# A change to a kernel

A Trainium2 kernel in raw Bass. Each change is traced through the code before it is run; then its result is given, and at the end why.

## The kernel

This version passes the check below. Parts that the changes do not touch are left out, as marked.

~~~python
from contextlib import ExitStack
import concourse.bass as bass
import numpy as np
from concourse import mybir
ALU = mybir.AluOpType
ACT = mybir.ActivationFunctionType
AX_X = mybir.AxisListType.X
F32 = mybir.dt.float32
I32 = mybir.dt.int32
BF16 = mybir.dt.bfloat16
P = 128
S = 64
V = 32
D = S + 3 * V
TILE_NODES = 125
BLOCKS = 17
CAP = BLOCKS * P
REC = 8
COUNT_COLS = 4
COUNT_BUFS = 4
EPS = 1e-5
RAW, DIST, VR, RS = 0, D, 2 * D, 2 * D + V
FEAT = RS + 3 * S
HALF = 2 * D
SS = S * S
KV = 2 * V
MIX = V * KV
VV = V * V
QC = VV // P
ROUND = 1024
R0, R1 = SS // ROUND, MIX // ROUND
RS_ALL = R0 + R1
USES = R0 + 3 * R1
def used(r):
    return r + 1 if r < R0 else R0 + 3 * (r + 1 - R0)
class Named:
    pass
def layer_scales(layer):
    i3 = 1.0 / np.sqrt(3.0)
    if layer == 0:
        m, f0, f1 = 1.0 / np.sqrt(S + V), 1.0 / np.sqrt(S * S + V * V), 1.0 / np.sqrt(2 * S * V)
        return dict(m_ss=m, m_vv=i3 * m, m_sv=m, m_vs=m, l_s=S ** -0.5, l_v=V ** -0.5,
                    u_ss=f0, u_vv=i3 * f0, u_sv=f1, u_vs=f1)
    return dict(m_ss=S ** -0.5, m_vv=i3 * V ** -0.5, m_sv=S ** -0.5, m_vs=V ** -0.5,
                l_s=S ** -0.5, l_v=V ** -0.5, u_ss=1.0 / S, u_vv=i3 / V,
                u_sv=(S * V) ** -0.5, u_vs=(S * V) ** -0.5)
def build(nc, x, src, dst, attr, weights, out, tiles=None):
    N = x.shape[0]
    E = src.shape[0]
    NT = N // TILE_NODES
    assert NT * TILE_NODES == N and NT % 2 == 0
    COLS = -(-E // P)
    LAST = E - (P - 1) * COLS
    GROUP = COUNT_COLS * COUNT_BUFS
    STEPS = -(-COLS // GROUP)
    W = STEPS * GROUP
    SPILL0 = NT * CAP
    SLOTS = SPILL0 + COLS * P
    FILL = next(k for k in range(256, 0, -1) if SLOTS // P % k == 0)
    FILLS = SLOTS // P // FILL
    assert FILLS * FILL * P == SLOTS and 0 < LAST <= COLS and (COUNT_COLS + 1) * NT <= 512
    TRASH = N
    tiles = tiles or NT
    slots = nc.dram_tensor("slots", [SLOTS, REC], F32).ap()
    x_mid = nc.dram_tensor("x_mid", [N, D], F32).ap()
    ZROWS = -(-(N + P) // P) * P
    spill_sums = nc.dram_tensor("spill_sums", [ZROWS, FEAT], F32).ap()
    with ExitStack() as whole:
        def sb(name, shape, dt=F32, ctx=whole):
            return ctx.enter_context(nc.sbuf_tensor(name, shape, dt))
        def sem(name):
            return whole.enter_context(nc.semaphore(name))
        def bank(name, n=1):
            return whole.enter_context(nc.psum_tensor(name, [P, 512 * n], F32))
# ... lines 75 to 77 left out
        small_ps = bank("small_ps")
        VRT = slice(2 * D, 2 * D + TILE_NODES)
        ident = sb("ident", [P, P])
        after = sb("after", [P, P])
        ones_f = sb("ones_f", [P, P])
        node_iota_i = sb("node_iota_i", [P, TILE_NODES], I32)
        node_iota = sb("node_iota", [P, TILE_NODES])
# ... lines 85 to 118 left out
        so.after = sb("after_bf", [P, P], BF16, early)
        so.ones = sb("ones_bf", [P, P], BF16, early)
        so.onehot = sb("bucket_onehot", [P, 2, COUNT_COLS + 1, NT], BF16, early)
        so.pick = sb("pick", [P, 2, COUNT_COLS, NT], F32, early)
        so.before = sb("before", [P, 2, NT], F32, early)
# ... lines 124 to 128 left out
        recs = [sb(f"recs{b}", [P, BLOCKS, REC]) for b in range(2)]
        feat = [sb(f"feat{b}", [P, BLOCKS, FEAT]) for b in range(2)]
        onehot = [sb(f"onehot{b}", [P, BLOCKS, TILE_NODES]) for b in range(2)]
# ... lines 132 to 138 left out
        q3 = sb("q3", [P, 3 * VV])
        ys_t = sb("ys_t", [P, TILE_NODES])
        v_t = sb("v_t", [3 * V, TILE_NODES])
        work = sb("work", [P, 3 * ROUND])
        q = sb("q", [P, V * V])
        q_t = sb("q_t", [P, V * V // P, TILE_NODES])
        upd = sb("upd", [P, D])
        lin = sb("lin", [P, D])
# ... lines 147 to 149 left out
        res = [sb(f"res{b}", [P, D]) for b in range(2)]
        spill_in = [sb(f"spill_in{b}", [P, FEAT]) for b in range(2)]
# ... lines 152 to 158 left out
        hot, counted, ranking, ranked, packed = sem("hot"), sem("counted"), sem("ranking"), sem("ranked"), sem("packed")
# ... lines 160 to 163 left out
        HM = TILE_NODES
        def layer_sems(layer):
            s = {}
            for n in ("hot", "vr_mul", "vr", "scaled", "edges_done", "z_out", "turned", "turned_out", "agg",
                      "y_out", "y_turned", "y_turned_out", "prods", "prods_used", "upd", "q_mul", "q_add",
                      "q_ready", "q_turned", "q_turned_out", "lin", "lin_out", "h_part", "h_ready", "squares",
                      "deviation", "inverse", "normed",
                      "sp_rec", "sp_x", "sp_link", "sp_diag", "sp_keys", "sp_feat", "sp_sum", "sp_idx",
                      "sp_old", "sp_new", "sp_put", "sp_zero", "sp_zeroed", "sp_done"):
                s[n] = sem(f"{n}_l{layer}")
            for n in ("rec_in", "gathered", "x_in", "stored", "spill_in"):
                s[n] = [sem(f"{n}{b}_l{layer}") for b in range(2)]
            return s
        LS = [layer_sems(layer) for layer in range(2)]
        block = whole.enter_context(nc.Block())
        def sweep(eng, step):
            step(0, 0, 0, True, False)
            step(1, 0, 1, True, True)
            step(2, 1, 0, True, True)
            with eng.Fori(1, tiles // 2 - 1) as i:
                step(2 * i + 1, i, 1, True, True)
                step(2 * i + 2, i + 1, 0, True, True)
            step(tiles - 1, tiles // 2 - 1, 1, True, True)
            step(tiles, tiles // 2, 0, False, True)
        def at_least(t, n):
            return not isinstance(t, int) or t >= n
        @block.sync
        def _(sp):
            sp.wait_ge(padded, 3)
            for to, frm, w in ((so.src_i, src, 1), (so.dst_i, dst, 1), (so.attr, attr, 4)):
                full = (P - 1) * COLS * w
                sp.dma_start(to[0:P - 1, 0:COLS * w], frm[0:full].rearrange("(p c) -> p c", p=P - 1)).then_inc(edges_in, 16)
                sp.dma_start(to[P - 1:P, 0:LAST * w], frm[full:E * w].rearrange("(p c) -> p c", p=1)).then_inc(edges_in, 16)
            sp.wait_ge(empty_made, 2)
            slots_v = slots.rearrange("(p k) c -> p (k c)", p=P)
# ... lines 199 to 216 left out
            for layer in range(2):
                s = LS[layer]
                table, to = (x, x_mid) if layer == 0 else (x_mid, out)
                if layer == 1:
                    for b in range(2):
                        sp.wait_ge(LS[0]["stored"][b], 16 * (tiles // 2))
                with sp.If(n_spill > 0):
                    sp.wait_ge(s["sp_zero"], 1)
# ... lines 225 to 230 left out
                    with sp.Fori(0, n_spill) as k:
                        sp.wait_ge(s["sp_put"], k * 16)
                        sp.dma_start(spill_rec[:, :], slots[bass.ds(k * P + SPILL0, P), :]).then_inc(s["sp_rec"], 16)
                sp.wait_ge(s["sp_done"], 1)
                def step(t, half, b, edges, nodes, s=s, table=table, to=to):
                    if edges:
                        if at_least(t, 2):
                            sp.wait_ge(s["edges_done"], t - 1)
                        sp.dma_start(recs[b][:, :, :], slots[bass.ds(t * CAP, CAP), :].rearrange("(p k) c -> p k c", k=BLOCKS)
                                     ).then_inc(s["rec_in"][b], 16)
                        with sp.If(n_spill > 0):
                            sp.dma_start(spill_in[b][0:HM, :], spill_sums[bass.ds(t * HM, HM), :]).then_inc(s["spill_in"][b], 16)
                    if at_least(t, 3):
                        sp.wait_ge(s["normed"], t - 2)
                        sp.dma_start(to[bass.ds((t - 3) * HM, HM), :], res[1 - b][0:HM, :]).then_inc(s["stored"][1 - b], 16)
                    if edges:
                        if at_least(t, 2):
                            sp.wait_ge(s["h_ready"], t - 1)
                            sp.wait_ge(s["q_mul"], t - 1)
                        sp.dma_start(xt[b][0:HM, :], table[bass.ds(t * HM, HM), :]).then_inc(s["x_in"][b], 16)
                sweep(sp, step)
                for t in (tiles - 2, tiles - 1):
                    sp.wait_ge(s["normed"], t + 1)
                    sp.dma_start(to[t * HM:(t + 1) * HM, :], res[t % 2][0:HM, :]).then_inc(s["stored"][t % 2], 16)
            for b in range(2):
                sp.wait_ge(LS[1]["stored"][b], 16 * (tiles // 2))
        @block.gpsimd
        def _(g):
# ... lines 259 to 272 left out
            def carry():
                g.sem_inc(dma_go, 1)
# ... lines 275 to 290 left out
            for layer in range(2):
# ... lines 292 to 295 left out
                        g.wait_ge(LS[0]["stored"][b], 16 * (tiles // 2))
# ... lines 297 to 316 left out
                def gather(half, b, free, s=s, table=table):
                    if free is not None:
                        g.wait_ge(s["edges_done"], free)
                    g.wait_ge(s["rec_in"][b], 16 * half + 16)
                    carry()
                    for k in range(BLOCKS):
                        g.indirect_dma_start(out=feat[b][:, k, RAW:RAW + D], out_offset=None, in_=table[:, :],
                                             in_offset=bass.IndirectOffsetOnAxis(ap=recs[b][:, k, 0:1].bitcast(I32), axis=0)
                                             ).then_inc(s["gathered"][b], 16)
                def vector_products(n, nb, nh, s=s):
                    g.wait_ge(s["x_in"][nb], 16 * nh + 16)
                    g.wait_ge(s["y_out"], 4 * n + 4)
                    g.wait_ge(s["q_ready"], n)
                    g.tensor_tensor(q3[0:HM, :].rearrange("p (i u v) -> p i u v", i=3, u=V),
                                    xt[nb][0:HM, S:D].rearrange("p (u i) -> p i u", i=3).unsqueeze(3).broadcast_to([HM, 3, V, V]),
                                    yv[nb][0:HM, :, 0:V].unsqueeze(2).broadcast_to([HM, 3, V, V]), ALU.mult).then_inc(s["q_mul"], 1)
                gather(0, 0, None)
                gather(0, 1, None)
                with g.Fori(1, tiles // 2) as i:
                    vector_products(2 * i - 2, 0, i - 1)
                    gather(i, 0, 2 * i - 1)
                    vector_products(2 * i - 1, 1, i - 1)
                    gather(i, 1, 2 * i)
                vector_products(tiles - 2, 0, tiles // 2 - 1)
                vector_products(tiles - 1, 1, tiles // 2 - 1)
        @block.vector
        def _(ve):
            ve.memset(so.empty[:, :, :], 0.0).then_inc(empty_made, 1)
# ... lines 345 to 362 left out
            def chain(ins):
                nonlocal n
                n += 1
                ins.then_inc(keyed, 1)
                ve.wait_ge(keyed, n)
# ... lines 368 to 392 left out
                    def link(ins):
                        nonlocal m
                        m += 1
                        ins.then_inc(ranking, 1)
                        ve.wait_ge(ranking, 10 * c + m)
# ... lines 398 to 430 left out
            for layer in range(2):
                s = LS[layer]
                SPILL_LINKS = 16
                with ve.If(n_spill > 0):
                    if layer == 1:
                        ve.wait_ge(LS[0]["edges_done"], tiles)
# ... lines 437 to 439 left out
                    with ve.Fori(0, n_spill) as k:
                        m = 0
                        def link(ins, s=s, k=k):
                            nonlocal m
                            m += 1
                            ins.then_inc(s["sp_link"], 1)
                            ve.wait_ge(s["sp_link"], SPILL_LINKS * k + m)
# ... lines 447 to 475 left out
                        ve.wait_ge(s["sp_old"], 16 * k + 16)
                        ve.tensor_tensor(spill_rows[:, 0:HALF], spill_rows[:, 0:HALF], sum_lo[:, 0:HALF], ALU.add).then_inc(s["sp_new"], 1)
                        ve.tensor_tensor(spill_rows[:, HALF:FEAT], spill_rows[:, HALF:FEAT], sum_hi[:, 0:FEAT - HALF], ALU.add).then_inc(s["sp_new"], 1)
                ve.wait_ge(s["sp_done"], 1)
                def step(t, half, b, edges, nodes, s=s):
                    if edges:
                        ve.wait_ge(s["rec_in"][b], 16 * half + 16)
                        if at_least(t, 2):
                            ve.wait_ge(s["edges_done"], t - 1)
                        ve.tensor_tensor(onehot[b][:, :, :], recs[b][:, :, 1:2].broadcast_to([P, BLOCKS, HM]),
                                         node_iota[:, :].unsqueeze(1).broadcast_to([P, BLOCKS, HM]), ALU.is_equal).then_inc(s["hot"], 1)
                        ve.wait_ge(s["gathered"][b], 16 * BLOCKS * half + 16 * BLOCKS)
                        if at_least(t, 2):
                            ve.wait_ge(s["upd"], RS_ALL * (t - 1))
                        elif at_least(t, 1):
                            ve.wait_ge(s["vr"], t)
                        vr = work[:, 0:BLOCKS * 3 * V].rearrange("p (k u i) -> p k u i", u=V, i=3)
                        ve.tensor_tensor(vr, feat[b][:, :, S:D].rearrange("p k (u i) -> p k u i", i=3),
                                         recs[b][:, :, 2:5].unsqueeze(2).broadcast_to([P, BLOCKS, V, 3]), ALU.mult).then_inc(s["vr_mul"], 1)
                        ve.wait_ge(s["vr_mul"], t + 1)
                        ve.tensor_reduce(feat[b][:, :, VR:VR + V], vr, AX_X, ALU.add).then_inc(s["vr"], 1)
                    if not nodes:
                        return
                    n, nb, nh = t - 1, 1 - b, (half if b == 1 else half - 1)
                    X = xt[nb][0:HM, :]
                    ve.wait_ge(s["x_in"][nb], 16 * nh + 16)
                    ve.wait_ge(s["q_mul"], n + 1)
                    ve.wait_ge(s["q_turned"], 2 * n)
                    ve.tensor_tensor(q[0:HM, :], q3[0:HM, 0:VV], q3[0:HM, VV:2 * VV], ALU.add).then_inc(s["q_add"], 1)
                    ve.wait_ge(s["q_add"], n + 1)
                    ve.tensor_tensor(q[0:HM, :], q[0:HM, :], q3[0:HM, 2 * VV:3 * VV], ALU.add).then_inc(s["q_ready"], 1)
                    if at_least(t, 2):
                        normalise(t - 2, half - 1, b, s)
                    if edges:
                        ve.wait_ge(s["vr"], t + 1)
                    else:
                        ve.wait_ge(s["upd"], RS_ALL * n)
                    ve.wait_ge(s["h_part"], 3 * n)
                    ve.wait_ge(s["y_out"], 4 * n + 4)
                    for r in range(R0):
                        ve.wait_ge(s["prods"], RS_ALL * n + r + 1)
                        if r >= 2:
                            ve.wait_ge(s["upd"], RS_ALL * n + r - 1)
                        wk = work[0:HM, ROUND * (r % 2):ROUND * (r % 2) + ROUND].rearrange("p (w u) -> p w u", u=S)
                        ve.tensor_tensor(wk, prods_ps[r % 2][0:HM, :].rearrange("p (w u) -> p w u", u=S),
                                         X[:, 0:S].unsqueeze(1).broadcast_to([HM, ROUND // S, S]), ALU.mult).then_inc(s["prods_used"], 1)
                        ve.wait_ge(s["prods_used"], USES * n + used(r))
                        ve.tensor_reduce(upd[0:HM, ROUND // S * r:ROUND // S * (r + 1)], wk, AX_X, ALU.add).then_inc(s["upd"], 1)
                    wk = work[0:HM, :].rearrange("p (i w k) -> p i w k", i=3, k=KV)
                    upd1 = upd[0:HM, S:D].rearrange("p (w i) -> p i w", i=3)
                    for r in range(R0, R0 + R1):
                        ve.wait_ge(s["prods"], RS_ALL * n + r + 1)
                        ve.wait_ge(s["upd"], RS_ALL * n + r)
                        for i in range(3):
                            ve.tensor_tensor(wk[:, i, :, :], prods_ps[r % 2][0:HM, :].rearrange("p (w k) -> p w k", k=KV),
                                             yv[nb][0:HM, i, :].unsqueeze(1).broadcast_to([HM, ROUND // KV, KV]), ALU.mult).then_inc(s["prods_used"], 1)
                        ve.wait_ge(s["prods_used"], USES * n + used(r))
                        w0 = ROUND // KV * (r - R0)
                        ve.tensor_reduce(upd1[:, :, w0:w0 + ROUND // KV], wk, AX_X, ALU.add).then_inc(s["upd"], 1)
                    ve.wait_ge(s["lin_out"], 2 * n + 2)
                    ve.wait_ge(s["normed"], n)
                    ve.scalar_tensor_tensor(h[0:HM, :], X, 2.0, lin[0:HM, :], ALU.mult, ALU.add).then_inc(s["h_part"], 1)
                    ve.wait_ge(s["upd"], RS_ALL * n + RS_ALL)
                    ve.wait_ge(s["h_part"], 3 * n + 1)
                    ve.tensor_tensor(h[0:HM, :], h[0:HM, :], upd[0:HM, :], ALU.add).then_inc(s["h_part"], 1)
                    ve.wait_ge(s["h_part"], 3 * n + 2)
                    ve.tensor_reduce(stats[0:HM, 0:1], h[0:HM, :], AX_X, ALU.add).then_inc(s["h_part"], 1)
                    ve.wait_ge(s["h_part"], 3 * n + 3)
                    ve.tensor_scalar(stats[0:HM, 1:2], stats[0:HM, 0:1], -1.0 / D, None, ALU.mult).then_inc(s["h_ready"], 1)
                def normalise(n, half, b, s):
                    ve.wait_ge(s["deviation"], n + 1)
                    ve.wait_ge(s["stored"][b], 16 * half)
                    ve.reciprocal(stats[0:HM, 4:5], stats[0:HM, 3:4]).then_inc(s["inverse"], 1)
                    ve.wait_ge(s["inverse"], n + 1)
                    ve.tensor_scalar(res[b][0:HM, :], h[0:HM, :], stats[0:HM, 1:2], stats[0:HM, 4:5], ALU.add, ALU.mult
                                     ).then_inc(s["normed"], 1)
                sweep(ve, step)
                normalise(tiles - 1, tiles // 2 - 1, 1, s)
        @block.tensor
        def _(te):
            te.wait_ge(iotas, 9)
            te.wait_ge(consts, 1)
            with te.Fori(0, STEPS) as i:
                for b in range(COUNT_BUFS):
                    te.wait_ge(hot, COUNT_BUFS * i + b + 1)
                    cnt = (sum_lo, sum_hi)[b % 2][:, 0:(COUNT_COLS + 1) * NT]
                    hots = so.onehot[:, b % 2, :, :].rearrange("p j b -> p (j b)")
# ... lines 563 to 572 left out
            for layer in range(2):
# ... lines 574 to 583 left out
                def sum_edges(t, half, b, ks, s=s):
                    for k in ks:
                        if k == 0:
                            te.wait_ge(s["hot"], t + 1)
                            te.wait_ge(s["vr"], t + 1)
                        te.wait_ge(s["scaled"], BLOCKS * t + k + 1)
                        lhs = onehot[b][:, k, :]
                        te.matmul(sum_lo[0:HM, 0:HALF], lhs, feat[b][:, k, 0:HALF], start=(k == 0), stop=(k == BLOCKS - 1))
                        mm = te.matmul(sum_hi[0:HM, 0:FEAT - HALF], lhs, feat[b][:, k, HALF:FEAT], start=(k == 0), stop=(k == BLOCKS - 1))
                        if k == 0:
                            with te.If(n_spill > 0):
                                te.wait_ge(s["spill_in"][b], 16 * half + 16)
                                te.matmul(sum_lo[0:HM, 0:HALF], ident[0:HM, 0:HM], spill_in[b][0:HM, 0:HALF], start=False, stop=False)
                                te.matmul(sum_hi[0:HM, 0:FEAT - HALF], ident[0:HM, 0:HM], spill_in[b][0:HM, HALF:FEAT], start=False, stop=False)
                        if k == BLOCKS - 1:
                            mm.then_inc(s["edges_done"], 1)
                def step(t, half, b, edges, nodes, s=s, w=w):
                    cuts = [range(0, 6), range(6, 10), range(10, 14), range(14, BLOCKS)]
                    if not nodes:
                        for ks in cuts:
                            sum_edges(t, half, b, ks)
                        return
                    n = t - 1
                    nb = 1 - b
                    idn = ident[0:HM, 0:HM]
                    def turn_q(part):
                        for c in range(QC // 2):
                            mm = te.transpose(turn_ps[:, HM * c:HM * c + HM], q[0:HM, P * (c + part * QC // 2):P * (c + part * QC // 2 + 1)], idn)
                        mm.then_inc(s["q_turned"], 1)
                    def bilinear(r):
                        if r >= 2:
                            te.wait_ge(s["prods_used"], USES * n + used(r - 2))
                        elif at_least(n, 1) and at_least(t, 2):
                            te.wait_ge(s["prods_used"], USES * n - USES + used(r + RS_ALL - 2))
                        for hh in range(2):
                            c = ROUND * r + 512 * hh
                            rows = slice(S, P) if c < SS else slice(0, P)
                            mm = te.matmul(prods_ps[r % 2][0:HM, 512 * hh:512 * hh + 512], ys_t[rows, :], w.bil[rows, c:c + 512],
                                           start=True, stop=True)
                        mm.then_inc(s["prods"], 1)
                    te.wait_ge(s["z_out"], 4 * n + 4)
                    te.wait_ge(s["q_turned_out"], 2 * n)
                    for c in range(4):
                        te.transpose(turn_ps[:, HM * c:HM * c + HM], sums[0:HM, P * c:P * c + P], idn)
                    te.wait_ge(s["lin_out"], 2 * n)
                    te.transpose(small_ps[0:V, VRT], sums[0:HM, 4 * P:FEAT], idn).then_inc(s["turned"], 1)
                    te.wait_ge(s["turned_out"], 2 * n + 2)
                    te.matmul(small_ps[0:HM, D:D + S], sums_t[:, 0:HM], w.msg0[:, :], start=True, stop=False)
                    te.matmul(small_ps[0:HM, D:D + S], vr_t[:, :], w.msg_vr[:, :], start=False, stop=True)
                    for i in range(3):
                        mm = te.matmul(small_ps[0:HM, D + S + V * i:D + S + V * i + V], sums_t[:, HM * (i + 1):HM * (i + 2)], w.msg1[:, :],
                                       start=True, stop=True)
                    mm.then_inc(s["agg"], 1)
                    te.wait_ge(s["y_out"], 4 * n + 4)
                    te.transpose(turn_ps[:, 0:HM], ys[nb][0:HM, :], idn)
                    te.transpose(turn_ps[0:3 * V, HM:2 * HM], yx[nb][0:HM, :], idn).then_inc(s["y_turned"], 1)
                    te.wait_ge(s["y_turned_out"], 2 * n + 2)
                    bilinear(0)
                    bilinear(1)
                    te.wait_ge(s["q_ready"], n + 1)
                    turn_q(0)
                    if edges:
                        sum_edges(t, half, b, cuts[0])
                    bilinear(2)
                    if edges:
                        sum_edges(t, half, b, cuts[1])
                    bilinear(3)
                    te.wait_ge(s["q_turned_out"], 2 * n + 1)
                    turn_q(1)
                    if edges:
                        sum_edges(t, half, b, cuts[2])
                    bilinear(4)
                    te.wait_ge(s["q_turned_out"], 2 * n + 2)
                    te.matmul(small_ps[0:HM, S:D], v_t[:, :], w.lin1[:, :], start=True, stop=True)
                    te.matmul(small_ps[0:HM, 0:S], ys_t[:, :], w.lin0[:, :], start=True, stop=False)
                    for c in range(QC):
                        mm = te.matmul(small_ps[0:HM, 0:S], q_t[:, c, :], w.vv[:, c, :], start=False, stop=(c == QC - 1))
                    mm.then_inc(s["lin"], 1)
                    bilinear(5)
                    if edges:
                        sum_edges(t, half, b, cuts[3])
                sweep(te, step)
        @block.scalar
        def _(ac):
            ac.wait_ge(keys_ready, 1)
            with ac.Fori(0, STEPS) as i:
                for b in range(COUNT_BUFS):
                    o = (COUNT_BUFS * i + b) * COUNT_COLS
                    cols = bass.ds(o, COUNT_COLS)
                    ac.wait_ge(scattered[b], 16 * COUNT_COLS * i)
                    ac.copy(so.rec[:, b, :, 0:1].bitcast(I32), so.dst_i[:, cols].unsqueeze(2)).then_inc(packed, 1)
                    ac.copy(so.rec[:, b, :, 1:2], so.local[:, cols].unsqueeze(2)).then_inc(packed, 1)
                    ac.copy(so.rec[:, b, :, 2:6], so.attr[:, bass.ds(o * 4, COUNT_COLS * 4)].rearrange("p (j f) -> p j f", f=4)
                            ).then_inc(packed, 1)
                    ac.copy(so.rec[:, b, :, 6:7], so.src[:, cols].unsqueeze(2)).then_inc(packed, 1)
            for layer in range(2):
                s = LS[layer]
                def deviation(n, s=s):
                    ac.wait_ge(s["h_ready"], n + 1)
                    ac.activation(sq[0:HM, :], h[0:HM, :], ACT.Square, bias=stats[0:HM, 1:2], accum_out=stats[0:HM, 2:3]).then_inc(s["squares"], 1)
                    ac.wait_ge(s["squares"], n + 1)
                    ac.activation(stats[0:HM, 3:4], stats[0:HM, 2:3], ACT.Sqrt, bias=eps_col[0:HM, :], scale=1.0 / D).then_inc(s["deviation"], 1)
                def scale_edges(t, half, b, ks, s=s):
                    for k in ks:
                        if k == 0:
                            ac.wait_ge(s["gathered"][b], 16 * BLOCKS * half + 16 * BLOCKS)
                        f = feat[b][:, k, :]
                        ac.activation(f[:, DIST:DIST + D], f[:, RAW:RAW + D], ACT.Copy, scale=recs[b][:, k, 5:6])
                        for i in range(3):
                            last = ac.activation(f[:, RS + S * i:RS + S * i + S], f[:, RAW:RAW + S], ACT.Copy, scale=recs[b][:, k, 2 + i:3 + i])
                        last.then_inc(s["scaled"], 1)
                def step(t, half, b, edges, nodes, s=s):
                    cuts = [range(0, 6), range(6, 12), range(12, BLOCKS)]
                    if not nodes:
                        for ks in cuts:
                            scale_edges(t, half, b, ks)
                        return
                    n, nb, nh = t - 1, 1 - b, (half if b == 1 else half - 1)
                    ac.wait_ge(s["x_in"][nb], 16 * nh + 16)
                    if at_least(t, 3):
                        ac.wait_ge(s["y_turned"], n - 1)
                        ac.wait_ge(s["prods_used"], USES * (n - 1))
                        ac.wait_ge(s["q_mul"], n - 1)
                    xv = xt[nb][0:HM, S:D].rearrange("p (u i) -> p i u", i=3)
                    ac.copy(ys[nb][0:HM, 0:S], xt[nb][0:HM, 0:S]).then_inc(s["y_out"], 1)
                    ac.copy(yx[nb][0:HM, :].rearrange("p (i u) -> p i u", i=3), xv)
                    ac.copy(yv[nb][0:HM, :, V:KV], xv).then_inc(s["y_out"], 1)
                    ac.wait_ge(s["edges_done"], n + 1)
                    lo = sum_lo[0:HM, 0:HALF].rearrange("p (c f) -> p c f", c=2)
                    groups = sums[0:HM, P:4 * P].rearrange("p (i f) -> p i f", i=3)
                    ac.copy(sums[0:HM, 0:P].rearrange("p (c f) -> p c f", c=2), lo[:, :, 0:S]).then_inc(s["z_out"], 1)
                    ac.copy(groups[:, :, S:P].rearrange("p i (c u) -> p i c u", c=2),
                            lo[:, :, S:D].rearrange("p c (u i) -> p i c u", i=3)).then_inc(s["z_out"], 1)
                    ac.copy(groups[:, :, 0:S], sum_hi[0:HM, V:V + 3 * S].rearrange("p (i f) -> p i f", i=3)).then_inc(s["z_out"], 1)
                    ac.copy(sums[0:HM, 4 * P:FEAT], sum_hi[0:HM, 0:V]).then_inc(s["z_out"], 1)
                    ac.wait_ge(s["turned"], n + 1)
                    ac.copy(sums_t[:, :], turn_ps[:, 0:4 * HM]).then_inc(s["turned_out"], 1)
                    ac.copy(vr_t[:, :], small_ps[0:V, VRT]).then_inc(s["turned_out"], 1)
                    ac.wait_ge(s["agg"], n + 1)
                    ac.copy(ys[nb][0:HM, S:2 * S], small_ps[0:HM, D:D + S]).then_inc(s["y_out"], 1)
                    ac.copy(yv[nb][0:HM, :, 0:V], small_ps[0:HM, D + S:2 * D].rearrange("p (i u) -> p i u", i=3)).then_inc(s["y_out"], 1)
                    ac.wait_ge(s["y_turned"], n + 1)
                    ac.copy(ys_t[:, :], turn_ps[:, 0:HM]).then_inc(s["y_turned_out"], 1)
                    ac.copy(v_t[:, :], turn_ps[0:3 * V, HM:2 * HM]).then_inc(s["y_turned_out"], 1)
                    if at_least(t, 2):
                        deviation(t - 2)
                    for part in range(2):
                        if edges:
                            scale_edges(t, half, b, cuts[part])
                        ac.wait_ge(s["q_turned"], 2 * n + part + 1)
                        ac.copy(q_t[:, QC // 2 * part:QC // 2 * (part + 1), :], turn_ps[:, 0:QC // 2 * HM].rearrange("p (c n) -> p c n", n=HM)
                                ).then_inc(s["q_turned_out"], 1)
                    if edges:
                        scale_edges(t, half, b, cuts[2])
                    ac.wait_ge(s["lin"], n + 1)
                    ac.wait_ge(s["h_part"], 3 * n)
                    ac.copy(lin[0:HM, 0:S], small_ps[0:HM, 0:S]).then_inc(s["lin_out"], 1)
                    ac.copy(lin[0:HM, S:D].rearrange("p (u i) -> p u i", i=3),
                            small_ps[0:HM, S:D].rearrange("p (i u) -> p u i", i=3)).then_inc(s["lin_out"], 1)
                sweep(ac, step)
                deviation(tiles - 1)
_WEIGHTS = {
    "m_ss": ("L0_gnn_wm000", "L1_gnn_Wm_ss"), "m_vv": ("L0_gnn_wm110", "L1_gnn_Wm_vv"),
    "m_sv": ("L0_gnn_wm011", "L1_gnn_Wm_sv"), "m_vs": ("L0_gnn_wm101", "L1_gnn_Wm_vs"),
# ... lines 748 to 752 left out
def laid_out(name, a):
    if name in ("u_ss", "u_vs"):
        a = a.transpose(1, 2, 0)
        return np.ascontiguousarray(a.reshape(S, SS) if name == "u_ss" else a)
    if name == "u_sv":
        return np.ascontiguousarray(a.transpose(0, 2, 1))
    if name == "u_vv":
        return np.ascontiguousarray(a.reshape(V * V, S))
    return np.ascontiguousarray(a.reshape(-1, a.shape[-1]))
def kernel(**inputs):
# ... lines 763 to 766 left out
    def given(name, a):
        arrays[name] = a
        return nc.dram_tensor(name, a.shape, mybir.dt.from_np(a.dtype), kind="ExternalInput").ap()
# ... lines 770 to 775 left out
    out = nc.dram_tensor("out", inputs["x"].shape, F32, kind="ExternalOutput").ap()
# ... lines 777 to 780 left out
~~~

## The check

Each version is built for the chip and then run in the instruction-level simulator with its race detector on. The run must end, and the outputs must be finite and agree with the reference within bounds. A version can fail by a data race, a semaphore race, a deadlock, NaN or inf, wrong values, a read of memory that it has not written, or a refusal by the build. The simulator fills memory that was never written with NaN and refuses most reads of bytes that still belong to an earlier tile.

## Change 1, to the kernel above

~~~diff
--- before.py
+++ after.py
@@ -177,14 +177,16 @@
         LS = [layer_sems(layer) for layer in range(2)]
         block = whole.enter_context(nc.Block())
         def sweep(eng, step):
-            step(0, 0, 0, True, False)
-            step(1, 0, 1, True, True)
-            step(2, 1, 0, True, True)
+            step(0, 0, 0, True, True, False)
+            step(1, 0, 1, True, True, True)
+            step(2, 1, 0, True, True, True)
             with eng.Fori(1, tiles // 2 - 1) as i:
-                step(2 * i + 1, i, 1, True, True)
-                step(2 * i + 2, i + 1, 0, True, True)
-            step(tiles - 1, tiles // 2 - 1, 1, True, True)
-            step(tiles, tiles // 2, 0, False, True)
+                step(2 * i + 1, i, 1, True, True, True)
+                step(2 * i + 2, i + 1, 0, True, True, True)
+            step(tiles - 1, tiles // 2 - 1, 1, False, True, True)
+            step(tiles, tiles // 2, 0, False, False, True)
+        def following(half, b):
+            return (half, 1) if b == 0 else (half + 1, 0)
         def at_least(t, n):
             return not isinstance(t, int) or t >= n
         @block.sync
@@ -232,26 +234,35 @@
                         sp.wait_ge(s["sp_put"], k * 16)
                         sp.dma_start(spill_rec[:, :], slots[bass.ds(k * P + SPILL0, P), :]).then_inc(s["sp_rec"], 16)
                 sp.wait_ge(s["sp_done"], 1)
-                def step(t, half, b, edges, nodes, s=s, table=table, to=to):
-                    if edges:
-                        if at_least(t, 2):
-                            sp.wait_ge(s["edges_done"], t - 1)
-                        sp.dma_start(recs[b][:, :, :], slots[bass.ds(t * CAP, CAP), :].rearrange("(p k) c -> p k c", k=BLOCKS)
-                                     ).then_inc(s["rec_in"][b], 16)
-                        with sp.If(n_spill > 0):
-                            sp.dma_start(spill_in[b][0:HM, :], spill_sums[bass.ds(t * HM, HM), :]).then_inc(s["spill_in"][b], 16)
-                    if at_least(t, 3):
-                        sp.wait_ge(s["normed"], t - 2)
-                        sp.dma_start(to[bass.ds((t - 3) * HM, HM), :], res[1 - b][0:HM, :]).then_inc(s["stored"][1 - b], 16)
+                def load_records(t, b, s=s):
+                    sp.dma_start(recs[b][:, :, :], slots[bass.ds(t * CAP, CAP), :].rearrange("(p k) c -> p k c", k=BLOCKS)
+                                 ).then_inc(s["rec_in"][b], 16)
+                def load_spill_sums(t, b, s=s):
+                    with sp.If(n_spill > 0):
+                        sp.dma_start(spill_in[b][0:HM, :], spill_sums[bass.ds(t * HM, HM), :]).then_inc(s["spill_in"][b], 16)
+                def step(t, half, b, prep, edges, nodes, s=s, table=table, to=to):
+                    if prep:
+                        if at_least(t, 1):
+                            sp.wait_ge(s["edges_done"], t)
+                        load_spill_sums(t + 1, 1 - b)
                     if edges:
                         if at_least(t, 2):
                             sp.wait_ge(s["h_ready"], t - 1)
                             sp.wait_ge(s["q_mul"], t - 1)
                         sp.dma_start(xt[b][0:HM, :], table[bass.ds(t * HM, HM), :]).then_inc(s["x_in"][b], 16)
+                    if prep and not (isinstance(t, int) and t + 2 >= tiles):
+                        sp.wait_ge(s["scaled"], BLOCKS * t + BLOCKS)
+                        sp.wait_ge(s["vr"], t + 1)
+                        load_records(t + 2, b)
+                    if at_least(t, 2):
+                        sp.wait_ge(s["normed"], t - 1)
+                        sp.dma_start(to[bass.ds((t - 2) * HM, HM), :], res[b][0:HM, :]).then_inc(s["stored"][b], 16)
+                load_records(0, 0)
+                load_records(1, 1)
+                load_spill_sums(0, 0)
                 sweep(sp, step)
-                for t in (tiles - 2, tiles - 1):
-                    sp.wait_ge(s["normed"], t + 1)
-                    sp.dma_start(to[t * HM:(t + 1) * HM, :], res[t % 2][0:HM, :]).then_inc(s["stored"][t % 2], 16)
+                sp.wait_ge(s["normed"], tiles)
+                sp.dma_start(to[(tiles - 1) * HM:tiles * HM, :], res[1][0:HM, :]).then_inc(s["stored"][1], 16)
             for b in range(2):
                 sp.wait_ge(LS[1]["stored"][b], 16 * (tiles // 2))
         @block.gpsimd
@@ -330,15 +341,13 @@
                     g.tensor_tensor(q3[0:HM, :].rearrange("p (i u v) -> p i u v", i=3, u=V),
                                     xt[nb][0:HM, S:D].rearrange("p (u i) -> p i u", i=3).unsqueeze(3).broadcast_to([HM, 3, V, V]),
                                     yv[nb][0:HM, :, 0:V].unsqueeze(2).broadcast_to([HM, 3, V, V]), ALU.mult).then_inc(s["q_mul"], 1)
+                def step(t, half, b, prep, edges, nodes, s=s):
+                    if prep:
+                        gather(*following(half, b), t if at_least(t, 1) else None)
+                    if nodes:
+                        vector_products(t - 1, 1 - b, half if b == 1 else half - 1)
                 gather(0, 0, None)
-                gather(0, 1, None)
-                with g.Fori(1, tiles // 2) as i:
-                    vector_products(2 * i - 2, 0, i - 1)
-                    gather(i, 0, 2 * i - 1)
-                    vector_products(2 * i - 1, 1, i - 1)
-                    gather(i, 1, 2 * i)
-                vector_products(tiles - 2, 0, tiles // 2 - 1)
-                vector_products(tiles - 1, 1, tiles // 2 - 1)
+                sweep(g, step)
         @block.vector
         def _(ve):
             ve.memset(so.empty[:, :, :], 0.0).then_inc(empty_made, 1)
@@ -477,39 +486,31 @@
                         ve.tensor_tensor(spill_rows[:, 0:HALF], spill_rows[:, 0:HALF], sum_lo[:, 0:HALF], ALU.add).then_inc(s["sp_new"], 1)
                         ve.tensor_tensor(spill_rows[:, HALF:FEAT], spill_rows[:, HALF:FEAT], sum_hi[:, 0:FEAT - HALF], ALU.add).then_inc(s["sp_new"], 1)
                 ve.wait_ge(s["sp_done"], 1)
-                def step(t, half, b, edges, nodes, s=s):
-                    if edges:
-                        ve.wait_ge(s["rec_in"][b], 16 * half + 16)
-                        if at_least(t, 2):
-                            ve.wait_ge(s["edges_done"], t - 1)
-                        ve.tensor_tensor(onehot[b][:, :, :], recs[b][:, :, 1:2].broadcast_to([P, BLOCKS, HM]),
-                                         node_iota[:, :].unsqueeze(1).broadcast_to([P, BLOCKS, HM]), ALU.is_equal).then_inc(s["hot"], 1)
-                        ve.wait_ge(s["gathered"][b], 16 * BLOCKS * half + 16 * BLOCKS)
-                        if at_least(t, 2):
-                            ve.wait_ge(s["upd"], RS_ALL * (t - 1))
-                        elif at_least(t, 1):
-                            ve.wait_ge(s["vr"], t)
-                        vr = work[:, 0:BLOCKS * 3 * V].rearrange("p (k u i) -> p k u i", u=V, i=3)
-                        ve.tensor_tensor(vr, feat[b][:, :, S:D].rearrange("p k (u i) -> p k u i", i=3),
-                                         recs[b][:, :, 2:5].unsqueeze(2).broadcast_to([P, BLOCKS, V, 3]), ALU.mult).then_inc(s["vr_mul"], 1)
-                        ve.wait_ge(s["vr_mul"], t + 1)
-                        ve.tensor_reduce(feat[b][:, :, VR:VR + V], vr, AX_X, ALU.add).then_inc(s["vr"], 1)
+                def prepare(t, half, b, free, s=s):
+                    ve.wait_ge(s["rec_in"][b], 16 * half + 16)
+                    if at_least(t, 2):
+                        ve.wait_ge(s["edges_done"], t - 1)
+                    ve.tensor_tensor(onehot[b][:, :, :], recs[b][:, :, 1:2].broadcast_to([P, BLOCKS, HM]),
+                                     node_iota[:, :].unsqueeze(1).broadcast_to([P, BLOCKS, HM]), ALU.is_equal).then_inc(s["hot"], 1)
+                    ve.wait_ge(s["gathered"][b], 16 * BLOCKS * half + 16 * BLOCKS)
+                    if free is not None:
+                        ve.wait_ge(*free)
+                    vr = work[:, 0:BLOCKS * 3 * V].rearrange("p (k u i) -> p k u i", u=V, i=3)
+                    ve.tensor_tensor(vr, feat[b][:, :, S:D].rearrange("p k (u i) -> p k u i", i=3),
+                                     recs[b][:, :, 2:5].unsqueeze(2).broadcast_to([P, BLOCKS, V, 3]), ALU.mult).then_inc(s["vr_mul"], 1)
+                    ve.wait_ge(s["vr_mul"], t + 1)
+                    ve.tensor_reduce(feat[b][:, :, VR:VR + V], vr, AX_X, ALU.add).then_inc(s["vr"], 1)
+                def step(t, half, b, prep, edges, nodes, s=s):
                     if not nodes:
+                        prepare(t + 1, *following(half, b), (s["vr"], t + 1))
                         return
                     n, nb, nh = t - 1, 1 - b, (half if b == 1 else half - 1)
                     X = xt[nb][0:HM, :]
                     ve.wait_ge(s["x_in"][nb], 16 * nh + 16)
-                    ve.wait_ge(s["q_mul"], n + 1)
-                    ve.wait_ge(s["q_turned"], 2 * n)
-                    ve.tensor_tensor(q[0:HM, :], q3[0:HM, 0:VV], q3[0:HM, VV:2 * VV], ALU.add).then_inc(s["q_add"], 1)
-                    ve.wait_ge(s["q_add"], n + 1)
-                    ve.tensor_tensor(q[0:HM, :], q[0:HM, :], q3[0:HM, 2 * VV:3 * VV], ALU.add).then_inc(s["q_ready"], 1)
-                    if at_least(t, 2):
-                        normalise(t - 2, half - 1, b, s)
-                    if edges:
-                        ve.wait_ge(s["vr"], t + 1)
+                    if at_least(n, 1) and at_least(t, 2):
+                        ve.wait_ge(s["upd"], RS_ALL * n)
                     else:
-                        ve.wait_ge(s["upd"], RS_ALL * n)
+                        ve.wait_ge(s["vr"], 2)
                     ve.wait_ge(s["h_part"], 3 * n)
                     ve.wait_ge(s["y_out"], 4 * n + 4)
                     for r in range(R0):
@@ -521,11 +522,23 @@
                                          X[:, 0:S].unsqueeze(1).broadcast_to([HM, ROUND // S, S]), ALU.mult).then_inc(s["prods_used"], 1)
                         ve.wait_ge(s["prods_used"], USES * n + used(r))
                         ve.tensor_reduce(upd[0:HM, ROUND // S * r:ROUND // S * (r + 1)], wk, AX_X, ALU.add).then_inc(s["upd"], 1)
+                    if at_least(t, 2):
+                        normalise(t - 2, half - 1, b, s)
+                    if prep:
+                        prepare(t + 1, *following(half, b), (s["upd"], RS_ALL * n + R0))
+                    ve.wait_ge(s["q_mul"], n + 1)
+                    ve.wait_ge(s["q_turned"], 2 * n)
+                    ve.tensor_tensor(q[0:HM, :], q3[0:HM, 0:VV], q3[0:HM, VV:2 * VV], ALU.add).then_inc(s["q_add"], 1)
+                    ve.wait_ge(s["q_add"], n + 1)
+                    ve.tensor_tensor(q[0:HM, :], q[0:HM, :], q3[0:HM, 2 * VV:3 * VV], ALU.add).then_inc(s["q_ready"], 1)
                     wk = work[0:HM, :].rearrange("p (i w k) -> p i w k", i=3, k=KV)
                     upd1 = upd[0:HM, S:D].rearrange("p (w i) -> p i w", i=3)
                     for r in range(R0, R0 + R1):
                         ve.wait_ge(s["prods"], RS_ALL * n + r + 1)
-                        ve.wait_ge(s["upd"], RS_ALL * n + r)
+                        if prep and r == R0:
+                            ve.wait_ge(s["vr"], t + 2)
+                        else:
+                            ve.wait_ge(s["upd"], RS_ALL * n + r)
                         for i in range(3):
                             ve.tensor_tensor(wk[:, i, :, :], prods_ps[r % 2][0:HM, :].rearrange("p (w k) -> p w k", k=KV),
                                              yv[nb][0:HM, i, :].unsqueeze(1).broadcast_to([HM, ROUND // KV, KV]), ALU.mult).then_inc(s["prods_used"], 1)
@@ -549,6 +562,7 @@
                     ve.wait_ge(s["inverse"], n + 1)
                     ve.tensor_scalar(res[b][0:HM, :], h[0:HM, :], stats[0:HM, 1:2], stats[0:HM, 4:5], ALU.add, ALU.mult
                                      ).then_inc(s["normed"], 1)
+                prepare(0, 0, 0, None)
                 sweep(ve, step)
                 normalise(tiles - 1, tiles // 2 - 1, 1, s)
         @block.tensor
@@ -597,11 +611,12 @@
                                 te.matmul(sum_hi[0:HM, 0:FEAT - HALF], ident[0:HM, 0:HM], spill_in[b][0:HM, HALF:FEAT], start=False, stop=False)
                         if k == BLOCKS - 1:
                             mm.then_inc(s["edges_done"], 1)
-                def step(t, half, b, edges, nodes, s=s, w=w):
-                    cuts = [range(0, 6), range(6, 10), range(10, 14), range(14, BLOCKS)]
+                def step(t, half, b, prep, edges, nodes, s=s, w=w):
+                    def some_edges(k0, k1):
+                        if edges:
+                            sum_edges(t, half, b, range(k0, k1))
                     if not nodes:
-                        for ks in cuts:
-                            sum_edges(t, half, b, ks)
+                        some_edges(0, BLOCKS)
                         return
                     n = t - 1
                     nb = 1 - b
@@ -627,6 +642,7 @@
                         te.transpose(turn_ps[:, HM * c:HM * c + HM], sums[0:HM, P * c:P * c + P], idn)
                     te.wait_ge(s["lin_out"], 2 * n)
                     te.transpose(small_ps[0:V, VRT], sums[0:HM, 4 * P:FEAT], idn).then_inc(s["turned"], 1)
+                    some_edges(0, 2)
                     te.wait_ge(s["turned_out"], 2 * n + 2)
                     te.matmul(small_ps[0:HM, D:D + S], sums_t[:, 0:HM], w.msg0[:, :], start=True, stop=False)
                     te.matmul(small_ps[0:HM, D:D + S], vr_t[:, :], w.msg_vr[:, :], start=False, stop=True)
@@ -634,34 +650,34 @@
                         mm = te.matmul(small_ps[0:HM, D + S + V * i:D + S + V * i + V], sums_t[:, HM * (i + 1):HM * (i + 2)], w.msg1[:, :],
                                        start=True, stop=True)
                     mm.then_inc(s["agg"], 1)
+                    some_edges(2, 3)
                     te.wait_ge(s["y_out"], 4 * n + 4)
                     te.transpose(turn_ps[:, 0:HM], ys[nb][0:HM, :], idn)
                     te.transpose(turn_ps[0:3 * V, HM:2 * HM], yx[nb][0:HM, :], idn).then_inc(s["y_turned"], 1)
+                    some_edges(3, 4)
                     te.wait_ge(s["y_turned_out"], 2 * n + 2)
                     bilinear(0)
                     bilinear(1)
+                    some_edges(4, 6)
+                    bilinear(2)
+                    some_edges(6, 8)
+                    bilinear(3)
+                    some_edges(8, 12)
+                    bilinear(4)
+                    some_edges(12, 14)
                     te.wait_ge(s["q_ready"], n + 1)
                     turn_q(0)
-                    if edges:
-                        sum_edges(t, half, b, cuts[0])
-                    bilinear(2)
-                    if edges:
-                        sum_edges(t, half, b, cuts[1])
-                    bilinear(3)
+                    some_edges(14, 16)
                     te.wait_ge(s["q_turned_out"], 2 * n + 1)
                     turn_q(1)
-                    if edges:
-                        sum_edges(t, half, b, cuts[2])
-                    bilinear(4)
+                    some_edges(16, BLOCKS)
+                    bilinear(5)
                     te.wait_ge(s["q_turned_out"], 2 * n + 2)
                     te.matmul(small_ps[0:HM, S:D], v_t[:, :], w.lin1[:, :], start=True, stop=True)
                     te.matmul(small_ps[0:HM, 0:S], ys_t[:, :], w.lin0[:, :], start=True, stop=False)
                     for c in range(QC):
                         mm = te.matmul(small_ps[0:HM, 0:S], q_t[:, c, :], w.vv[:, c, :], start=False, stop=(c == QC - 1))
                     mm.then_inc(s["lin"], 1)
-                    bilinear(5)
-                    if edges:
-                        sum_edges(t, half, b, cuts[3])
                 sweep(te, step)
         @block.scalar
         def _(ac):
@@ -692,11 +708,20 @@
                         for i in range(3):
                             last = ac.activation(f[:, RS + S * i:RS + S * i + S], f[:, RAW:RAW + S], ACT.Copy, scale=recs[b][:, k, 2 + i:3 + i])
                         last.then_inc(s["scaled"], 1)
-                def step(t, half, b, edges, nodes, s=s):
-                    cuts = [range(0, 6), range(6, 12), range(12, BLOCKS)]
+                EARLY = BLOCKS - 3
+                def linear_part(n, s=s):
+                    ac.wait_ge(s["lin"], n + 1)
+                    ac.wait_ge(s["h_part"], 3 * n)
+                    ac.copy(lin[0:HM, 0:S], small_ps[0:HM, 0:S]).then_inc(s["lin_out"], 1)
+                    ac.copy(lin[0:HM, S:D].rearrange("p (u i) -> p u i", i=3),
+                            small_ps[0:HM, S:D].rearrange("p (i u) -> p u i", i=3)).then_inc(s["lin_out"], 1)
+                def step(t, half, b, prep, edges, nodes, s=s):
+                    def scale_next(k0, k1):
+                        if prep:
+                            scale_edges(t + 1, *following(half, b), range(k0, k1))
                     if not nodes:
-                        for ks in cuts:
-                            scale_edges(t, half, b, ks)
+                        scale_edges(t, half, b, range(EARLY, BLOCKS))
+                        scale_next(0, EARLY)
                         return
                     n, nb, nh = t - 1, 1 - b, (half if b == 1 else half - 1)
                     ac.wait_ge(s["x_in"][nb], 16 * nh + 16)
@@ -716,6 +741,8 @@
                             lo[:, :, S:D].rearrange("p c (u i) -> p i c u", i=3)).then_inc(s["z_out"], 1)
                     ac.copy(groups[:, :, 0:S], sum_hi[0:HM, V:V + 3 * S].rearrange("p (i f) -> p i f", i=3)).then_inc(s["z_out"], 1)
                     ac.copy(sums[0:HM, 4 * P:FEAT], sum_hi[0:HM, 0:V]).then_inc(s["z_out"], 1)
+                    if at_least(t, 2):
+                        linear_part(t - 2)
                     ac.wait_ge(s["turned"], n + 1)
                     ac.copy(sums_t[:, :], turn_ps[:, 0:4 * HM]).then_inc(s["turned_out"], 1)
                     ac.copy(vr_t[:, :], small_ps[0:V, VRT]).then_inc(s["turned_out"], 1)
@@ -725,22 +752,19 @@
                     ac.wait_ge(s["y_turned"], n + 1)
                     ac.copy(ys_t[:, :], turn_ps[:, 0:HM]).then_inc(s["y_turned_out"], 1)
                     ac.copy(v_t[:, :], turn_ps[0:3 * V, HM:2 * HM]).then_inc(s["y_turned_out"], 1)
+                    if edges:
+                        scale_edges(t, half, b, range(EARLY, BLOCKS))
                     if at_least(t, 2):
                         deviation(t - 2)
-                    for part in range(2):
-                        if edges:
-                            scale_edges(t, half, b, cuts[part])
+                    for part, (k0, k1) in enumerate(((0, 8), (8, 10))):
+                        scale_next(k0, k1)
                         ac.wait_ge(s["q_turned"], 2 * n + part + 1)
                         ac.copy(q_t[:, QC // 2 * part:QC // 2 * (part + 1), :], turn_ps[:, 0:QC // 2 * HM].rearrange("p (c n) -> p c n", n=HM)
                                 ).then_inc(s["q_turned_out"], 1)
-                    if edges:
-                        scale_edges(t, half, b, cuts[2])
-                    ac.wait_ge(s["lin"], n + 1)
-                    ac.wait_ge(s["h_part"], 3 * n)
-                    ac.copy(lin[0:HM, 0:S], small_ps[0:HM, 0:S]).then_inc(s["lin_out"], 1)
-                    ac.copy(lin[0:HM, S:D].rearrange("p (u i) -> p u i", i=3),
-                            small_ps[0:HM, S:D].rearrange("p (i u) -> p u i", i=3)).then_inc(s["lin_out"], 1)
+                    scale_next(10, EARLY)
+                scale_edges(0, 0, 0, range(0, EARLY))
                 sweep(ac, step)
+                linear_part(tiles - 1)
                 deviation(tiles - 1)
 _WEIGHTS = {
     "m_ss": ("L0_gnn_wm000", "L1_gnn_Wm_ss"), "m_vv": ("L0_gnn_wm110", "L1_gnn_Wm_vv"),
~~~

### Trace

1. The hunks in the diff's order.
 - `sweep`: steps gain `prep`, true for t=0..tiles-2; `edges` is true to tiles-1. `following` gives the next tile's (half, b).
 - sync: records load two tiles ahead, gated by `scaled` and `vr`; spill sums load one tile ahead; the store of tile t-2 uses `res[b]`.
 - gpsimd: `gather(t+1)` comes before `vector_products(t-1)`.
 - vector: `prepare(t+1)` runs between rounds 3 and 4 with `normalise` in front of it; the `q` sums move after it.
 - tensor: edge matmuls are spread out, and `bilinear(5)` precedes the `lin` matmuls.
 - scalar: 14 of 17 edge blocks are scaled a tile early, and `linear_part(n)` moves to step n+2.

2. Constants: R0=4, R1=2, RS_ALL=6, USES=10, EARLY=14. Tile t uses buffer t%2, half t//2.

3. First trips. sync loads records 0 and 1 and spill sums 0. Pool gathers tile 0. Vector's `prepare(0)` brings `vr` to 1. Scalar scales blocks 0..13 of tile 0, then 14..16 in step 0, so `scaled` is 17, then 0..13 of tile 1 (31). Tensor step 0 sums tile 0. sync step 0 loads `xt[0]`, waits `scaled`>=17 and `vr`>=1, and loads tile 2 into `recs[0]`. In step 1 Pool's `gather(1, 0, 1)` waits `rec_in[0]`>=32, which that load supplies. The start moves.

4. Can records of tile t be overwritten too early? Readers of `recs[b]` are the gather, vector's `onehot` and `vr_mul`, and scalar's scales. `vr`>=t+1 follows `gathered` and `vr_mul` on vector, whose queue is strict FIFO; `scaled`>=17t+17 covers scalar. Within the tiles that exist the reload is safe.

5. Moving `linear_part` could make a cycle. Vector's end of step t waits `lin_out`>=2n+2, now produced by scalar in step t+1. Scalar there first needs `x_in` of tile t (sync step t, gated by `h_ready`>=t-1), `edges_done`>=t+1 and `lin`>=n+1, both from tensor step t. Tensor step t needs `q_ready`>=n+1, which vector gives before its end-of-step wait, and `prods_used` of round 3. Nothing waits for `h_ready` t. The final tile has `linear_part(tiles - 1)` after the sweep, so no cycle closes here.

6. Does `deviation(t-2)` stall? It waits `h_ready`>=t-1, hence `lin_out`>=2(t-1), given by `linear_part(t-2)` earlier in the same scalar step. Vector's `normalise(t-2)` then sits before `prepare(t+1)`; it needs rounds 0..3, for which tensor needs `y_turned_out` and blocks 0..7 of tile t, scaled in step t-1. The order holds.

7. `prepare(t+1)` needs `gathered` of tile t+1. Pool step t gathers it first, after `edges_done`>=t and the records from sync step t-1, which waited `scaled`>=17t. Scalar scales blocks 14..16 of tile t-1 in step t-1 ahead of its own `deviation`. `q_mul` follows on Pool after the gather, as vector expects. Middle trip t=5: `gather(3, 0, 5)` waits `rec_in[0]`>=64; the loads of tiles 0, 2, 4, 6 give 64.

8. `work`: rounds 0..3 of step t begin after `upd`>=6n (or `vr`>=2 at t=1). `prepare` overwrites columns 0..1631 after `upd`>=6n+4; round 4 waits `vr`>=t+2. With `prep` false, it waits `upd`>=6n+4. Every reuse has its wait.

9. PSUM and operand buffers. `sum_lo` and `sum_hi` are restarted by k=0 after `z_out`>=4n+4, when scalar has finished reading. `small_ps` is written at `VRT` only after `lin_out`>=2n, so scalar's delayed read is finished. `turn_ps` keeps its waits `q_turned_out` and `y_turned_out`. `q_t`, `ys_t` and `v_t` are rewritten in scalar step t after `linear_part(t-2)` saw `lin`>=n; `bilinear(5)` precedes that increment on tensor, whose matmuls complete in program order.

10. `res[b]`: `normalise(t-2, half-1, b)` waits `stored[b]`>=16*(half-1), the store of tile t-4, issued at sync step t-2. At t=tiles it is tile tiles-2 in `res[0]`; the last store uses `res[1]`. `spill_in[1-b]` is reloaded after `edges_done`>=t. Counts match.

11. The last looped trip. `with eng.Fori(1, tiles // 2 - 1)` ends with i=tiles/2-2, so its second step is t=tiles-2 with `prep` true. Is the load of tile t+2=tiles suppressed? The guard is `not (isinstance(t, int) and t + 2 >= tiles)`. In the loop `t` is `2 * i + 2`, a register expression, so `isinstance` is false and the guard passes. sync issues `load_records(tiles, 0)`.

12. Bounds of that load: rows tiles*CAP to tiles*CAP+2175. With tiles=NT this begins at `SPILL0`; `SLOTS` adds COLS*P rows, so it is in bounds once COLS>=17. E is not printed. The rows belong to the spill region of `slots`, and the values written to `recs[0]` are not used in that layer.

13. Is that write ordered with the next layer? It raises `rec_in[0]` of layer 0 from 16*(tiles/2) to 16*(tiles/2+1). The largest wait on that semaphore is `16 * half + 16` with half=tiles/2-1, so nothing ever waits for its completion. Layer 1 then issues `load_records(0, 0)` into the same `recs[0]`, on the fresh semaphore of `LS[1]`, and vector, Pool and scalar read it.

14. Could the waits on `LS[0]["stored"][b]` order it? Those stores are later DMAs on the same sync queue. The Trainium skill's DMA page says that completion is not FIFO per issuing engine, and that only a DMA's own full semaphore count shows its data has landed. A store of 125 partitions uses 5 engines, a 128-partition load 16, so the store's count does not cover the load. The layer 0 write and layer 1's write and reads of `recs[0]` have no ordering edge. If stale, the records would be spill rows, so the order matters.

15. Rest of the boundary: `recs[1]` gets no extra load, since t=tiles-3 loads tile tiles-1 and t=tiles-1 has `prep` false. Carries on Pool number one plus tiles-1, equal to the former 2+2*(tiles/2-1).

16. Weighing. Waits, banks and work areas of the pipeline close. One fault remains: the surplus record load at t=tiles-2, unguarded in the loop, whose write to `recs[0]` no wait orders before layer 1. In practice it lands early, so values would be right and no hang follows. The forecast is a data race on `recs[0]` when layer 1 loads its first records, with some doubt whether the detector credits queue order.

Verdict before the run: it fails with a data race (chance of passing: 45 in 100).

### Result

The version failed with a semaphore race.

~~~text
SemaphoreRace: The program ends on core 0 but no engine of the core is ordered after these semaphore increments. Wait for each on core 0 before the program ends (a plain Pool drain also waits for Pool's own DMAs):
  semaphore $218 rec_in0_l1: SP (I-465) (incremented it to 816)
~~~

## Trying a fix

Steps 11 and 13 found it. The 816 of `rec_in0_l1` is 51 times 16: 50 wanted loads and the surplus `load_records(tiles, 0)`, whose completion nothing awaits. A repair must await it in each layer; one wait on sync also orders layer 1's reload of `recs[0]`.

~~~diff
--- before.py
+++ after.py
@@ -264,4 +264,5 @@
                 sp.wait_ge(s["normed"], tiles)
                 sp.dma_start(to[(tiles - 1) * HM:tiles * HM, :], res[1][0:HM, :]).then_inc(s["stored"][1], 16)
+                sp.wait_ge(s["rec_in"][0], 16 * (tiles // 2) + 16)
             for b in range(2):
                 sp.wait_ge(LS[1]["stored"][b], 16 * (tiles // 2))
~~~

The wait asks for exactly the 816 that the semaphore reaches, so it cannot deadlock. In layer 0 it puts the surplus write before layer 1's first record load; in layer 1 it orders SP after the last increment. The surplus load still reads spill rows, which the failing run reached without a bounds complaint. The remaining risk is a race elsewhere in the pipeline that the first message hid; the traced waits make that unlikely. Chance of passing: 87 in 100.

The patched version passed the check.

The pass confirms that awaiting the surplus load closes the fault; the patched version was not run on a chip. "A repair must await it in each layer" is false: not issuing the load, by giving `step` the last looped trip outside `Fori`, where the `isinstance` guard works, would also do. The patch cures the fault but keeps a useless load per layer; layer 0's wait was not tested alone.

## Why change 1 failed

The rule comes from the message: the program may not end while a DMA's increment has no engine ordered after it. Before the change, sync loaded tile t's records under `edges`, which stopped at tile tiles-1, so vector's and Pool's `rec_in` waits counted every load.

On a chip, the unawaited load at the end of layer 1 writes bytes that nothing in this program reads afterwards. At the layer edge of the failing version two loads write `recs[0]`, and no printed wait between them covers the first, and the Trainium skill's DMA page orders no data writes that way. Whether that ever harms is not run and remains unclear.

The trace in hindsight. Step 13 followed the surplus load only from layer 0 into layer 1 and never took the same step to layer 1's end. `for b in range(2): sp.wait_ge(LS[1]["stored"][b], 16 * (tiles // 2))` is all SP waits for there in the failing version, and it names no `rec_in`.

Step 14 is partly false. It says layer 1's reads of `recs[0]` have no ordering edge. They wait for the full count of a 128-partition load, which uses 16 engines, and the Trainium skill's DMA page says each strongly ordered increment lands after every earlier write from its engine. The old load has therefore landed by then. It is likewise false that only a DMA's own full count shows that its data has landed: a later full count on the same queue that covers the same engines shows it too. Only the order of the two writes stays open in the printed lines; the spill code of layer 1 is partly left out. That rule likely also explains why `rec_in0_l0` is not in the message.

Step 5's "Nothing waits for `h_ready` t" is false as written: sync step t+1 and `deviation(t - 1)` in scalar step t+1 both wait for that count. Neither wait comes before the `linear_part(t - 1)` that vector needs, so the step's conclusion that no cycle closes stands.

Step 16 chose a data race, yet the run reached its end with only the increment reported. The patched version still issues the surplus load, but SP waits for it before layer 1's first load, so the two writes are ordered.

To carry over. When a prefetch distance grows, check the guard on the last looped trip, where an `isinstance(t, int)` test cannot fire if `t` is a register expression, and compare each semaphore's total increments with its largest wait, through the end of the last layer. A DMA's increment beyond the largest wait is not a fault by itself, but some engine must be ordered after it in another way before the program ends.
